# A change to a kernel

A Trainium2 kernel in raw Bass. Each change is traced through the code before it is run; then its result is given, and at the end why.

## The inputs

The reference program's inputs, by name, type and shape:

~~~text
x: float32 [12500, 32]
src: int32 [400000]
dst: int32 [400000]
edge_attr_10: float32 [400000, 10]
edge_attr_3: float32 [400000, 3]
edge_attr_32: float32 [400000, 32]
edge_weight: float32 [400000]
L1_gnn_u: float32 [1, 4]
L1_gnn_m1_g1: float32 [64]
L1_gnn_m1_b1: float32 [64]
L1_gnn_m1_w1: float32 [64, 64]
L1_gnn_m1_c1: float32 [64]
L1_gnn_m1_g2: float32 [64]
L1_gnn_m1_b2: float32 [64]
L1_gnn_m1_w2: float32 [64, 64]
L1_gnn_m1_c2: float32 [64]
L1_gnn_m1_g3: float32 [64]
L1_gnn_m1_b3: float32 [64]
L1_gnn_m1_w3: float32 [64, 64]
L1_gnn_m1_c3: float32 [64]
L1_gnn_m2_g1: float32 [96]
L1_gnn_m2_b1: float32 [96]
L1_gnn_m2_w1: float32 [96, 96]
L1_gnn_m2_c1: float32 [96]
L1_gnn_m2_g2: float32 [96]
L1_gnn_m2_b2: float32 [96]
L1_gnn_m2_w2: float32 [96, 96]
L1_gnn_m2_c2: float32 [96]
L1_gnn_m2_g3: float32 [96]
L1_gnn_m2_b3: float32 [96]
L1_gnn_m2_w3: float32 [96, 32]
L1_gnn_m2_c3: float32 [32]
L2_gnn_w: float32 [4, 32, 32]
L2_gnn_fc_w: float32 [1, 64]
L2_gnn_fc_b: float32 [1]
L2_gnn_bias: float32 [32]
L3_gnn_fc1_w1: float32 [10, 16]
L3_gnn_fc1_w2: float32 [16, 512]
L3_gnn_fc2_w1: float32 [10, 16]
L3_gnn_fc2_w2: float32 [16, 384]
~~~

## The kernel

This version passes the check below. Parts that the changes do not touch are left out, as marked.

~~~python
from contextlib import ExitStack
import numpy as np
import concourse.bass as bass
from concourse import mybir
P = 128
T = 5
SLOTS = 5
N, E, F = 12500, 400000, 32
NB = -(-N // P)
NP = NB * P
GROUPS = E // (P * T)
ITERS = GROUPS // SLOTS
# ... lines 13 to 21 left out
AX = mybir.AxisListType
EPS = 1e-5
SPAN = 16
STRIPS = 3
VT = 294
VR = VT * P
SCAN = VT // STRIPS
LONG = STRIPS * P
assert VR >= NP + E // SPAN and SCAN * STRIPS == VT and SCAN <= P
ONE, FULL = 1, 16
# ... lines 32 to 41 left out
def rep(ap, axis, n):
    a = ap.unsqueeze(axis)
    shape = list(a.shape)
    shape[axis] = n
    return a.broadcast_to(shape)
# ... lines 47 to 78 left out
def half_window_of(nc, eng, m, s, g):
    eng.sem_inc(s["windows"], 1)
# ... lines 81 to 87 left out
    before = further + GROUPS - 1
    dve.wait_ge(s[last], ONE + before + n)
def split_visits_dve(nc, dve, m, s, g, acc, width):
    first, n, further = half_window_of(nc, dve, m, s, g)
    before = further + g
    def add(k, at):
        dve.wait_ge(s["summed"], ONE + before + k + 1)
        dve.wait_ge(s["gained"], ONE + before + k)
        nc.vector.tensor_reduce(m["joined"][:, :], m["ps"][7][:, 0:PIECES * width].rearrange("p (k w) -> p w k", k=PIECES), AX.X, ALU.add
                                ).then_inc(s["added"], 1)
        dve.wait_ge(s["added"], ONE + before + k + 1)
        block = acc[:, bass.ds(at * width, width)]
        nc.vector.tensor_tensor(block, block, m["joined"][:, :], ALU.add).then_inc(s["gained"], 1)
# ... lines 101 to 106 left out
    before = further + g
# ... lines 108 to 141 left out
def stage_windows(nc, m, s):
    with nc.Block() as block:
        @block.vector
        def _(dve):
# ... lines 146 to 155 left out
            dve.wait_ge(s["turned"], ONE + 1)
# ... lines 157 to 190 left out
        def _(pe):
# ... lines 192 to 196 left out
            mm.then_inc(s["turned"], 1)
# ... lines 198 to 212 left out
def turn_keys_pe(nc, m, s, cols):
    for k in range(full_rows(cols)[1]):
# ... lines 215 to 219 left out
        mm.then_inc(s["turned"], 1)
def turn_keys_act(nc, act, m, s, cols):
    whole_tiles, banks = full_rows(cols)
    for k in range(banks):
        act.wait_ge(s["turned"], ONE + k + 1)
# ... lines 225 to 231 left out
        ins.then_inc(s["copied"], 1)
def turn_keys_sp(sp, m, s, cols, to):
    whole_tiles, banks = full_rows(cols)
    sp.wait_ge(s["copied"], ONE + banks)
# ... lines 236 to 272 left out
def stage_setup(nc, m, s):
    with nc.Block() as block:
        @block.sync
        def _(sp):
            sp.dma_start(m["src_int"][:, :], m["src"]).then_inc(s["loaded"], 16)
# ... lines 278 to 300 left out
        def _(dve):
# ... lines 302 to 307 left out
            nc.vector.tensor_scalar(m["before"][:, :], m["ramp"][:, :], m["part"][:, :], None, ALU.is_gt)
# ... lines 309 to 315 left out
            with dve.Fori(0, ITERS) as i:
                for j in range(SLOTS):
# ... lines 318 to 321 left out
                    nc.vector.tensor_tensor(cut(m["hot_high"][j][:, :], t=T), rep(m["high"][:, cols], 2, NB),
                                            rep(m["ramp"][:, 0:NB], 1, T), ALU.is_equal).then_inc(s["hot"], 1)
# ... lines 324 to 330 left out
        def _(pe):
# ... lines 332 to 337 left out
            with pe.Fori(0, ITERS) as i:
                for j in range(SLOTS):
                    pe.wait_ge(s["hot"], ONE + SLOTS * i + j + 1)
                    pe.sem_inc(s["going"], 1)
# ... lines 342 to 357 left out
class Ranks:
# ... lines 359 to 361 left out
    def at(self, i, n):
        return self.per * i + n
# ... lines 364 to 384 left out
    def turn_pe(self, pe, i, n):
# ... lines 386 to 389 left out
        pe.sem_inc(s["going"], 1)
# ... lines 391 to 402 left out
    def look_pe(self, pe, i, n):
# ... lines 404 to 408 left out
        pe.sem_inc(s["going"], 1)
# ... lines 410 to 424 left out
    def place_dve(self, dve, i, n):
        nc, m, s = self.nc, self.m, self.s
        dve.wait_ge(s["rank_picked"], ONE + self.at(i, n) + 1)
        with nc.allow_low_precision(reason="one term of each sum is a whole number below 2 ** 24, the others are zero"):
            nc.vector.tensor_reduce(m["places"][:, self.cols(i, n)], cut(m["picked"][:, :], t=T), AX.X, ALU.add).then_inc(s["rank_placed"], 1)
RANK_SEMS = "rank_hot rank_split rank_low rank_turned rank_looked rank_picked rank_placed"
def stage_convolve(nc, m, s):
    W = F + 1
    x = m["x"][:, :].rearrange("p (b f) -> p b f", f=F)
    ranks = Ranks(nc, m, s, 0, 5, lambda n: m["ps"][RAMP_BANK][:, 0:n])
    def hidden_pe(pe, i, j):
        pe.wait_ge(s["emb_in"][j], 16 * QUARTERS * (i + 1))
        pe.wait_ge(s["bent"], ONE + SLOTS * i + j)
        pe.sem_inc(s["going"], 1)
# ... lines 439 to 449 left out
    with nc.Block() as block:
# ... lines 451 to 515 left out
        def _(pe):
# ... lines 517 to 519 left out
            with pe.Fori(0, ITERS) as i:
                for j in range(SLOTS):
# ... lines 522 to 526 left out
                    pe.wait_ge(s["gathered"][j], 16 * T * (i + 1))
# ... lines 528 to 530 left out
        def _(sp):
# ... lines 532 to 537 left out
            def load(i, j):
                g = SLOTS * i + j
                sp.wait_ge(s["used"][j], ONE + i)
                sp.dma_start(m["index"][j][:, :], m["src"][:, bass.ds(g * T, T)]).then_inc(s["indexed"][j], 16)
# ... lines 542 to 546 left out
            def store(i, j):
# ... lines 548 to 551 left out
                sp.sem_inc(s["going_sp"], 1)
# ... lines 553 to 572 left out
        def _(pool):
            pool.wait_ge(s["stored"], 16)
            with pool.Fori(0, ITERS) as i:
                for j in range(SLOTS):
                    pool.wait_ge(s["indexed"][j], 16 * (i + 1))
                    pool.wait_ge(s["used"][j], ONE + i)
                    pool.sem_inc(s["going"], 1)
                    for t in range(T):
                        nc.gpsimd.indirect_dma_start(
                            out=m["rows"][j][:, t * SPLIT:(t + 1) * SPLIT], out_offset=None, in_=m["split_table"],
                            in_offset=bass.IndirectOffsetOnAxis(ap=m["index"][j][:, t:t + 1], axis=0),
                        ).then_inc(s["gathered"][j], 16)
# ... lines 585 to 638 left out
def stage_edges_first(nc, m, s):
# ... lines 640 to 643 left out
    with nc.Block() as block:
        @block.sync
        def _(sp):
            sp.dma_start(m["x_table"].rearrange("(b p) f -> p b f", p=P), x).then_inc(s["stored"], 16)
            for k, name in enumerate(("m1_w1", "m1_c1", "m1_g1", "m1_b1")):
                sp.dma_start(m["sb_" + name][:, :], m[name]).then_inc(s["weights"], 16)
            def load(i, j):
                g = SLOTS * i + j
                sp.wait_ge(s["turned"][j], ONE + i)
                sp.dma_start(m["index"][j][:, :], m["src"][:, bass.ds(g * T, T)]).then_inc(s["indexed"][j], 16)
# ... lines 654 to 666 left out
        def _(pool):
            pool.wait_ge(s["stored"], 16)
            with pool.Fori(0, ITERS) as i:
                for j in range(SLOTS):
                    pool.wait_ge(s["indexed"][j], 16 * (i + 1))
                    pool.wait_ge(s["turned"][j], ONE + i)
                    pool.sem_inc(s["going"], 1)
                    for t in range(T):
                        nc.gpsimd.indirect_dma_start(
                            out=m["rows"][j][:, t * C2:t * C2 + F], out_offset=None, in_=m["x_table"],
                            in_offset=bass.IndirectOffsetOnAxis(ap=m["index"][j][:, t:t + 1], axis=0),
                        ).then_inc(s["gathered"][j], 16)
        @block.vector
        def _(dve):
# ... lines 681 to 700 left out
            def flip(i, j):
                k = j % 2
                dve.wait_ge(s["turned"][j], ONE + i + 1)
                dve.wait_ge(s["multiplied"], ONE + (SLOTS * i + max(j - 1, 0)))
# ... lines 705 to 726 left out
        def _(act):
            roots_act(nc, act, s, 1, m["bn"][0:C2, 1:2])
            act.wait_ge(s["biased"], ONE + 1)
            with act.Fori(0, ITERS) as i:
                for j in range(SLOTS):
                    g = SLOTS * i + j
                    act.wait_ge(s["multiplied"], ONE + g + 1)
# ... lines 734 to 742 left out
        def _(pe):
# ... lines 744 to 753 left out
            def turn(i, j):
                pe.wait_ge(s["gathered"][j], 16 * T * (i + 1))
                pe.wait_ge(s["attr_in"][j], 16 * (i + 1))
                pe.wait_ge(s["flipped"], ONE + SLOTS * i + j)
                pe.sem_inc(s["going"], 1)
# ... lines 759 to 761 left out
                mm.then_inc(s["turned"][j], 1)
            def multiply(i, j):
# ... lines 764 to 766 left out
                pe.sem_inc(s["going"], 1)
                flipped = m["flipped"][j % 2]
                nc.tensor.matmul(m["ps"][4][0:H, :], m["w"][0:C2, 0:H], flipped[:, 0:512], start=True, stop=True)
                nc.tensor.matmul(m["ps"][5][0:H, 0:P], m["w"][0:C2, 0:H], flipped[:, 512:],
                                 start=True, stop=True).then_inc(s["multiplied"], 1)
# ... lines 772 to 800 left out
def stage_edges_second(nc, m, s):
    W = H + 1
# ... lines 803 to 805 left out
    there = lambda i, j, ahead: not isinstance(i, int) or 0 <= SLOTS * i + j + ahead < GROUPS
    at = lambda i, j, ahead: (i + (j + ahead) // SLOTS, (j + ahead) % SLOTS)
# ... lines 808 to 818 left out
    def products_pe(pe, i, j):
# ... lines 820 to 823 left out
        pe.sem_inc(s["going"], 1)
# ... lines 825 to 974 left out
def stage_nodes(nc, m, s):
    W = H + 1
    SW = SLAB * P
    with nc.Block() as block:
# ... lines 979 to 989 left out
        def _(act):
            roots_act(nc, act, s, 1, m["bn3"][0:H, 1:2])
            with act.Fori(0, SLABS) as i:
                act.wait_ge(s["turned"], ONE + i)
# ... lines 994 to 1017 left out
        def _(dve):
# ... lines 1019 to 1033 left out
            with dve.Fori(0, SLABS) as i:
                dve.wait_ge(s["turned"], ONE + i + 1)
# ... lines 1036 to 1087 left out
        def _(pe):
# ... lines 1089 to 1093 left out
            with pe.Fori(0, SLABS) as i:
                pe.wait_ge(s["slab"], ONE + i + 1)
                pe.wait_ge(s["flipped"], ONE + i)
                pe.sem_inc(s["going"], 1)
# ... lines 1098 to 1101 left out
                mm.then_inc(s["turned"], 1)
                pe.wait_ge(s["flipped"], ONE + i + 1)
                pe.wait_ge(s["agg_out"], ONE + i)
                pe.sem_inc(s["going"], 1)
# ... lines 1106 to 1108 left out
            for layer in range(3):
# ... lines 1110 to 1118 left out
                with pe.Fori(0, NCHUNKS) as c:
                    cols = bass.ds(c * CHUNK, CHUNK)
                    pe.wait_ge(s["lifted"], ONE + layer * NCHUNKS + c)
                    pe.sem_inc(s["going"], 1)
# ... lines 1123 to 1129 left out
            with pe.Fori(0, SLABS) as i:
                pe.wait_ge(s["slab"], ONE + SLABS + i + 1)
                pe.wait_ge(s["added"], ONE + i)
                pe.sem_inc(s["going"], 1)
# ... lines 1134 to 1137 left out
def stage_attention_tables(nc, m, s):
    with nc.Block() as block:
# ... lines 1140 to 1159 left out
        def _(pe):
# ... lines 1161 to 1166 left out
            with pe.Fori(0, SLABS) as i:
                pe.wait_ge(s["slab"], ONE + i + 1)
                pe.wait_ge(s["flipped"], ONE + i)
                pe.sem_inc(s["going"], 1)
# ... lines 1171 to 1173 left out
                mm.then_inc(s["turned"], 1)
                pe.wait_ge(s["flipped"], ONE + i + 1)
                pe.wait_ge(s["logits_out"], ONE + i)
                pe.sem_inc(s["going"], 1)
# ... lines 1178 to 1192 left out
        def _(act):
            with act.Fori(0, SLABS) as i:
                act.wait_ge(s["turned"], ONE + i)
                nc.scalar.copy(m["x_slab"][:, :], m["x"][:, bass.ds(i * SLAB * F, SLAB * F)]).then_inc(s["slab"], 1)
                act.wait_ge(s["turned"], ONE + i + 1)
# ... lines 1198 to 1201 left out
        def _(dve):
# ... lines 1203 to 1246 left out
            turned = m["ps"][4][:, 0:STRIPS * SCAN].rearrange("p (c q) -> p q c", q=SCAN)
            by_strip = lambda a: a[:, :].rearrange("p (q c) -> p q c", c=STRIPS)
            link(nc.vector.tensor_copy(by_strip(m["row_keys"]), turned))
# ... lines 1250 to 1260 left out
def stage_attention_scatter(nc, m, s):
# ... lines 1262 to 1266 left out
    def turned_further_dve(dve, i, j):
        _, n, further = half_window_of(nc, dve, m, s, SLOTS * i + j)
        dve.wait_ge(s["key_in"][j], 16 * (i + 1))
        with dve.If(n > 1):
# ... lines 1271 to 1275 left out
            dve.sem_inc(s["going_dve"], 1)
    def rows_dve(dve, i, j):
# ... lines 1278 to 1281 left out
        for k, (first, last) in enumerate(OF_BANK):
            whole = banks(j, k)[:, 0:(last - first) * OWN].rearrange("p (t k c) -> p t c k", k=PIECES, c=XA)
            ins = nc.vector.tensor_reduce(rows[:, first:last, :], whole, AX.X, ALU.add)
        ins.then_inc(s["joined"], 1)
    def own_pe(pe, i, j):
# ... lines 1287 to 1289 left out
        if not (isinstance(i, int) and g < 2):
            pe.wait_ge(s["joined"], ONE + g - 1)
        pe.sem_inc(s["going"], 1)
# ... lines 1293 to 1296 left out
        with pe.If(n > 1), pe.Fori(1, n) as k:
            w = nc.s_assert_within(first + k, 0, HALF_WINDOWS - 1, skip_runtime_bounds_check_because="visits end in the last window")
            pe.wait_ge(s["more_turned"], ONE + further + k)
            pe.sem_inc(s["going"], 1)
# ... lines 1301 to 1304 left out
    with nc.Block() as block:
        @block.sync
        def _(sp):
            def load(i, j):
                g = SLOTS * i + j
                if not (isinstance(i, int) and g < 3):
                    sp.wait_ge(s["joined"], ONE + g - 1)
                sp.sem_inc(s["going_sp"], 1)
# ... lines 1313 to 1339 left out
        def _(pool):
            with pool.Fori(0, ITERS) as i:
                for j in range(SLOTS):
                    pool.wait_ge(s["joined"], ONE + SLOTS * i + j + 1)
                    pool.wait_ge(s["place_now"][j], ONE + i + 1)
                    pool.sem_inc(s["going_pool"], 1)
                    for t in range(T):
                        nc.gpsimd.indirect_dma_start(
                            out=m["rows_dram"], out_offset=bass.IndirectOffsetOnAxis(ap=m["place_now"][j][:, t:t + 1], axis=0),
                            in_=m["rows"][j][:, t * XA:(t + 1) * XA], in_offset=None,
# ... lines 1350 to 1358 left out
def stage_attention_weigh(nc, m, s):
# ... lines 1360 to 1366 left out
    def weigh(eng, j, first, last):
        v, first, last = first // SPAN, first % SPAN, (last - 1) % SPAN + 1
        return eng.tensor_tensor(m["weighed"][j][:, v * SPAN * HF:(v + 1) * SPAN * HF].rearrange("p (h f e) -> p e h f", h=HEADS, f=F)[:, first:last],
                                 rep(of_tiles(j)[:, v, first:last, 0:F], 2, HEADS), rep(logits(j)[:, v, first:last], 3, F), ALU.mult)
    def tops_dve(dve, i, j):
        n = VSLOTS * i + j
        dve.wait_ge(s["row_in"][j], 16 * (i + 1))
        nc.vector.tensor_reduce(of_heads(m["most"][j][:, :]), of_tiles(j)[:, :, :, F:XA].rearrange("p v e h -> p v h e"), AX.X, ALU.max
                                ).then_inc(s["most"], 1)
        dve.wait_ge(s["own_in"][j], 16 * VG * (i + 1))
        for v in range(VG):
            ins = nc.vector.tensor_tensor(logits(j)[:, v], of_tiles(j)[:, v, :, F:XA], rep(m["own"][j][:, v * HEADS:(v + 1) * HEADS], 1, SPAN), ALU.add)
# ... lines 1379 to 1388 left out
        for v in range(VG):
            ins = nc.vector.tensor_tensor(logits(j)[:, v], logits(j)[:, v], rep(m["tops"][:, bass.ds(n * VH + v * HEADS, HEADS)], 1, SPAN), ALU.subtract)
        ins.then_inc(s["shifted"], 1)
    def sums_dve(dve, i, j):
# ... lines 1393 to 1395 left out
        nc.vector.tensor_reduce(of_heads(now("totals", n)), logits(j).rearrange("p v e h -> p v h e"), AX.X, ALU.add).then_inc(s["totalled"], 1)
# ... lines 1397 to 1399 left out
        nc.vector.tensor_reduce(m["vec"][j][:, :].rearrange("p (v w) -> p v w", v=VG),
                                m["weighed"][j][:, :].rearrange("p (v w e) -> p v w e", v=VG, w=HF), AX.X, ALU.add).then_inc(s["summed"], 1)
    with nc.Block() as block:
# ... lines 1403 to 1411 left out
        def _(pool):
            def owns(i, j):
                pool.wait_ge(s["source_now"][j], ONE + i + 1)
                pool.wait_ge(s["rows_free"][j], ONE + i)
                pool.sem_inc(s["going_pool"], 1)
                for v in range(VG):
                    nc.gpsimd.indirect_dma_start(
                        out=m["own"][j][:, v * HEADS:(v + 1) * HEADS], out_offset=None, in_=m["own_dram"],
                        in_offset=bass.IndirectOffsetOnAxis(ap=m["source_now"][j][:, v:v + 1], axis=0),
                    ).then_inc(s["own_in"][j], 16)
            def part(i, j):
# ... lines 1423 to 1426 left out
            with pool.Fori(0, VITERS - 1) as i:
                for j in range(VSLOTS):
                    part(i, j)
# ... lines 1430 to 1432 left out
            for j in range(VSLOTS):
                part(VITERS - 1, j)
# ... lines 1435 to 1477 left out
def stage_attention_tops(nc, m, s):
# ... lines 1479 to 1481 left out
    def widen(link, most, keys, before, after, same, length):
        d = 1
        while d < length:
            link(nc.vector.tensor_tensor(same[:, d:length], keys[:, d:length], keys[:, 0:length - d], ALU.not_equal))
            link(nc.vector.tensor_scalar(same[:, d:length], same[:, d:length], -BIG, None, ALU.mult))
            apart = rep(same[:, d:length], 1, HEADS) if len(most.shape) == 3 else same[:, d:length]
# ... lines 1488 to 1493 left out
    with nc.Block() as block:
        @block.vector
        def _(dve):
            link = Chain(dve, s["step"])
            dve.wait_ge(s["turned"], ONE + 1)
# ... lines 1499 to 1529 left out
        def _(pe):
# ... lines 1531 to 1533 left out
            mm.then_inc(s["turned"], 1)
# ... lines 1535 to 1553 left out
def stage_attention_unite(nc, m, s):
    W = HF + HEADS
# ... lines 1556 to 1558 left out
    def scale_dve(dve, i, j):
# ... lines 1560 to 1565 left out
        for v in range(VG):
            nc.vector.tensor_scalar(m["hot"][j][:, v * 2 * P:(v + 1) * 2 * P], m["ramp_two"][:, :], m["row_keys"][:, bass.ds(n * VG + v, 1)], None, ALU.is_equal)
            nc.vector.tensor_tensor(rows[:, v, 0:HF].rearrange("p (h f) -> p h f", f=F),
                                    m["vec"][j][:, v * HF:(v + 1) * HF].rearrange("p (h f) -> p h f", f=F), rep(factors[:, v], 2, F), ALU.mult)
        nc.vector.tensor_tensor(rows[:, :, HF:W], now("totals", n).rearrange("p (v h) -> p v h", h=HEADS), factors, ALU.mult
                                ).then_inc(s["scaled"], 1)
    def add_dve(dve, i, j):
        n = VSLOTS * i + j
        dve.wait_ge(s["summed"], ONE + n + 1)
        for v in range(VG):
            dve.sem_inc(s["windows"], 1)
            word = dve.value_load(m["first_row"][0:1, bass.ds(n * VG + v, 1)], min_val=0, max_val=NB - 1)
            b = nc.s_assert_within(word, 0, NB - 1, skip_runtime_bounds_check_because="a block's number")
            blocks = m["acc"][:, bass.ds(b * W, 2 * W)]
            dve.wait_ge(s["added"], ONE + n * VG + v)
            nc.vector.tensor_tensor(blocks, blocks, sums(j, v), ALU.add).then_inc(s["added"], 1)
    def products_pe(pe, i, j):
# ... lines 1583 to 1586 left out
        pe.sem_inc(s["going"], 1)
# ... lines 1588 to 1592 left out
    with nc.Block() as block:
        @block.sync
        def _(sp):
# ... lines 1596 to 1601 left out
            with sp.Fori(1, VITERS) as i:
                for j in range(VSLOTS):
                    sp.wait_ge(s["scaled"], ONE + VSLOTS * (i - 1) + j + 1)
                    sp.sem_inc(s["going_sp"], 1)
# ... lines 1606 to 1610 left out
        def _(dve):
# ... lines 1612 to 1628 left out
            with dve.Fori(0, SLABS) as i:
                dve.wait_ge(s["turned"], ONE + i)
                sums = m["acc"][:, bass.ds(i * SLAB * W, SLAB * W)].rearrange("p (b w) -> p b w", w=W)
                for h in range(HEADS):
                    ins = nc.vector.tensor_tensor(
                        m["slab"][:, :].rearrange("p (b f) -> p b f", b=SLAB)[:, :, h * F:(h + 1) * F],
                        sums[:, :, h * F:(h + 1) * F],
                        rep(m["total"][:, bass.ds(i * SLAB * HEADS, SLAB * HEADS)].rearrange("p (b h) -> p b h", h=HEADS)[:, :, h], 2, F),
# ... lines 1637 to 1643 left out
            link(nc.vector.tensor_tensor(cubed(m["x"]), cubed(m["x"]), rep(m["sb_bias"][:, :], 1, NB), ALU.add))
            layer_norm(nc, dve, link, s, 1, cubed(m["x"]), cubed(m["tmp"]), m["mean"][:, :], m["root"][:, :])
        @block.scalar
        def _(act):
            with act.Fori(0, SLABS) as i:
                act.wait_ge(s["turned"], ONE + i + 1)
# ... lines 1650 to 1654 left out
        def _(pe):
# ... lines 1656 to 1662 left out
            with pe.Fori(0, SLABS) as i:
                pe.wait_ge(s["slab"], ONE + i + 1)
                pe.wait_ge(s["flipped"], ONE + i)
                pe.sem_inc(s["going"], 1)
                for b in range(SLAB):
                    mm = nc.tensor.transpose(m["ps"][b // 4][:, b % 4 * P:(b % 4 + 1) * P], m["slab"][:, b * P:(b + 1) * P], m["ident"][:, :])
                mm.then_inc(s["turned"], 1)
                pe.wait_ge(s["flipped"], ONE + i + 1)
                pe.wait_ge(s["result_out"], ONE + i)
                pe.sem_inc(s["going"], 1)
# ... lines 1673 to 1676 left out
U8, K16 = 8, 16
EMB = 10
SCALE1 = 1.0 / (EMB ** 0.5 * K16 ** 0.5 * (4 * U8) ** 0.5)
SCALE2 = 1.0 / (EMB ** 0.5 * K16 ** 0.5 * (2 * U8) ** 0.5)
# ... lines 1681 to 1696 left out
def stage_directions(nc, m, s):
    with nc.Block() as block:
        @block.sync
        def _(sp):
# ... lines 1701 to 1710 left out
            for dotted in range(2):
                for u in range(U8):
                    rows = m["w_second"][K16 * u:K16 * (u + 1), 4 * U8 * dotted:4 * U8 * (dotted + 1)]
                    for k in range(2):
                        part = m["conv_w2"][:, (1 - k) * P:(2 - k) * P].rearrange("k (o e n) -> k o e n", e=2, n=U8)[:, :, dotted, u]
                        sp.dma_start(rows[:, k * U8:(k + 1) * U8], part, allow_slow_non_contiguous=True).then_inc(s["weights"], 16)
                    part = m["conv_w2"][:, 256 + 64 * dotted:320 + 64 * dotted].rearrange("k (o n) -> k o n", n=U8)[:, :, u]
                    sp.dma_start(rows[:, 2 * U8:3 * U8], part, allow_slow_non_contiguous=True).then_inc(s["weights"], 16)
# ... lines 1719 to 1721 left out
            sp.dma_start(m["x_table"].rearrange("(b p) f -> p b f", p=P), m["tmp"][:, :].rearrange("p (b f) -> p b f", f=F)).then_inc(s["stored"], 16)
# ... lines 1723 to 1726 left out
        def _(dve):
# ... lines 1728 to 1737 left out
            link(nc.vector.tensor_scalar(m["part_at"][:, :], m["starts"][:, :], m["part"][:, :], None, ALU.add))
# ... lines 1739 to 1750 left out
            link(nc.vector.tensor_reduce(m["length"][:, :], m["squared"][:, 0:COLS * 3].rearrange("p (c k) -> p c k", k=3), AX.X, ALU.add))
            reciprocal_root(nc, dve, link, s, 1, m["length"][:, :])
            link(nc.vector.tensor_tensor(dirs, dirs, rep(m["length"][:, :], 2, 3), ALU.mult))
# ... lines 1754 to 1760 left out
            link(nc.vector.tensor_copy(m["unit_int"][:, P:P + 1], m["part"][:, :]))
# ... lines 1762 to 1766 left out
            link(nc.vector.tensor_copy(place, m["part"][:, :]))
# ... lines 1768 to 1774 left out
def stage_tensor_product(nc, m, s):
    W = F
    CHUNKS = 4
    blocks = lambda: m["u"][:, :].rearrange("p (t b w) -> p t b w", t=T, b=4)
    axes = lambda j: m["axes"][j][:, :].rearrange("p (t c) -> p t c", c=3)
# ... lines 1780 to 1789 left out
    def at(i, j, off):
        return i + (j + off) // SLOTS, (j + off) % SLOTS
    def there(i, j, off):
        return not isinstance(i, int) or 0 <= SLOTS * i + j + off < GROUPS
    def hot(g, k):
        return nc.vector.scalar_tensor_tensor(cut(m["onehot_more"][:, :], t=T), rep(m["keys"][:, bass.ds(T * g, T)], 2, P),
                                              m["starts"][:, bass.ds(k, 1)], rep(m["ramp"][:, :], 1, T), ALU.subtract, ALU.is_equal)
    def words_of(eng, g):
        eng.sem_inc(s["windows"], 1)
        word = eng.value_load(m["window"][32:33, bass.ds(g, 1)], min_val=0, max_val=2 ** 30)
        block = lambda v: nc.s_assert_within(v, 0, HALF_WINDOWS - 1, skip_runtime_bounds_check_because="a half window's number")
        visits = lambda v: nc.s_assert_within(v, 0, NB, skip_runtime_bounds_check_because="a group's visits")
        return block(word & 255), visits((word >> 15) & 127), block(word >> 22), visits((word >> 8) & 127)
    def turn_words(eng, i, j):
        g = SLOTS * i + j
        if isinstance(i, int) and not 0 <= g < GROUPS:
# ... lines 1806 to 1816 stand in the diff
        if again:
            sp.wait_ge(s["gated"], ONE + g - SLOTS + 1)
        sp.dma_start(m["key_row"][j % 3][:, :], key_row_of(m, g, "dst_rows")).then_inc(s["key_in"][j], 16)
        sp.dma_start(m["axes"][j][:, :], m["dirs_dram"][:, bass.ds(g * 3 * T, 3 * T)]).then_inc(s["axes_in"][j], 16)
        sp.dma_start(m["strength"][j][:, :], m["edge_weight"][:, bass.ds(g * T, T)]).then_inc(s["axes_in"][j], 16)
        if again:
            sp.wait_ge(s["doubled"], ONE + CHUNKS * (g - SLOTS + 1))
        for k, name in enumerate(("h1", "h2")):
            sp.dma_start(m[name][j][:, :],
                         m["hidden_dram"][bass.ds(g, 1), K16 * k:K16 * (k + 1), :].rearrange("g h e -> (g h) e").unsqueeze(0).broadcast_to([U8, K16, T * P])
                         ).then_inc(s["hidden_in"][j], 16)
        if again:
# ... lines 1829 to 1834 stand in the diff
        rows = m["rows_x"][j][:, :].rearrange("p (t b w) -> p t b w", t=T, b=4)
        nc.scalar.copy(blocks()[:, :, :, K16:K16 + U8], rows).then_inc(s["copied"][j], 1)
    def act_hot(act, i, j):
        g = SLOTS * i + j
        act.wait_ge(s["hot_in"][j], 16 * (i + 1))
        if not (isinstance(i, int) and g < 2):
            act.wait_ge(s["first_summed"], ONE + g - 1)
        nc.scalar.copy(m["onehot"][j % 3][:, :], m["hot_half"][j][:, :]).then_inc(s["hot_whole"], 1)
    def act_flip(act, i, j, half):
        act.wait_ge(s["turned"], ONE + 2 * (SLOTS * i + j) + half + 1)
# ... lines 1845 to 1854 left out
    def act_turn(act, i, j):
# ... lines 1856 to 1864 left out
            act_tanh(act, *at(i, j, -2))
        if there(i, j, 1):
            act_flip(act, *at(i, j, 1), 1)
        if there(i, j, 0):
            act_units(act, i, j, 1)
        if there(i, j, -1):
# ... lines 1871 to 1890 stand in the diff
            dve.wait_ge(s["hidden_in"][j], 32 * (i + 1))
        for pair in range(2):
            dve.wait_ge(s["brackets"], ONE + CHUNKS * (SLOTS * i + j) + 2 * half + pair + 1)
            nc.vector.tensor_tensor(m["first"][2 * half + pair][:, :].rearrange("p (k e) -> p k e", k=2), bank_pair(4 + 2 * pair, width),
                                    rep(m["h1"][j][:, columns(half)], 1, 2), ALU.mult).then_inc(s["weighted"], 1)
    def dve_second(dve, i, j, half):
        width = HALVES[half][1]
        for pair in range(2):
            dve.wait_ge(s["spread"], ONE + CHUNKS * (SLOTS * i + j) + 2 * half + pair + 1)
            nc.vector.tensor_tensor(m["second"][pair][:, :].rearrange("p (k e) -> p k e", k=2)[:, :, columns(half)],
                                    bank_pair(4 + 2 * pair, width), rep(m["h2"][j][:, columns(half)], 1, 2),
                                    ALU.mult).then_inc(s["doubled"], 1)
    def dve_totals(dve, i, j):
        g = SLOTS * i + j
        r, out = axes(j), returned()
# ... lines 1906 to 1909 left out
        dve.wait_ge(s["prepared"], ONE + (min(g + 4, GROUPS) if isinstance(i, int) else g + 4))
        nc.vector.tensor_tensor(along, out[:, :, 1:4, 0:K16], rep(r, 3, K16), ALU.mult).then_inc(s["along"], 1)
        nc.vector.tensor_tensor(vectors, rep(out[:, :, 0, K16:K16 + U8], 2, 3), rep(r, 3, U8), ALU.mult).then_inc(s["vector_parts"], 1)
        dve.wait_ge(s["along"], ONE + g + 1)
        nc.vector.tensor_reduce(summed, along.rearrange("p t c w -> p t w c"), AX.X, ALU.add).then_inc(s["totalled"], 1)
        dve.wait_ge(s["vector_parts"], ONE + g + 1)
        nc.vector.tensor_tensor(vectors, vectors, out[:, :, 1:4, K16:K16 + U8], ALU.add).then_inc(s["vectored"], 1)
        dve.wait_ge(s["totalled"], ONE + g + 1)
        nc.vector.tensor_tensor(cut(m["unbounded"][:, :], t=T), summed, out[:, :, 0, 0:K16], ALU.add).then_inc(s["summed_up"], 1)
    def dve_bound(dve, i, j):
# ... lines 1920 to 1922 left out
        nc.vector.tensor_tensor(rows[:, :, 0:K16], cut(m["bounded"][:, :], t=T), rep(m["strength"][j][:, :], 2, K16),
                                ALU.mult).then_inc(s["gated"], 1)
    def dve_rows(dve, i, j):
# ... lines 1926 to 1929 left out
        nc.vector.tensor_tensor(rows[:, :, K16:ST].rearrange("p t (w c) -> p t c w", c=3),
                                m["vectors"][:, :].rearrange("p (t c w) -> p t c w", t=T, c=3),
                                rep(rows[:, :, 0:U8], 2, 3), ALU.mult).then_inc(s["edge_rows"], 1)
    def dve_turned_further(dve, i, j, n):
        def turned(k):
            return nc.vector.tensor_scalar(m["turned_more"][:, :], m["key_row"][j % 3][:, :], m["part_at"][:, k], None, ALU.is_equal)
        with dve.If(n > 1):
            _, visits, further = half_window_of(nc, dve, m, s, SLOTS * i + j)
            dve.wait_ge(s["key_in"][j], 16 * (i + 1))
            turned(slice(1, 2)).then_inc(s["more_turned"], 1)
            with dve.If(visits > 2), dve.Fori(2, visits) as k:
                dve.wait_ge(s["more_owned"], ONE + further + k - 1)
                turned(bass.ds(k, 1)).then_inc(s["more_turned"], 1)
            dve.wait_ge(s["more_owned"], ONE + further + visits - 1)
            dve.sem_inc(s["going_dve"], 1)
# ... lines 1945 to 1957 left out
        add = dve_add
# ... lines 1959 to 1967 left out
    def dve_turn(dve, i, j):
# ... lines 1969 to 1972 left out
        if there(i, j, 1):
            dve_front(dve, *at(i, j, 1))
# ... lines 1975 to 1982 left out
        if there(i, j, -3):
            dve_further_visits(dve, *at(i, j, -3), n)
        if there(i, j, -2):
            dve_bound(dve, *at(i, j, -2))
            dve_rows(dve, *at(i, j, -2))
        if there(i, j, 0):
# ... lines 1989 to 1994 stand in the diff
        for chunk in range(CHUNKS):
            if chunk % 2 == 0 and not (isinstance(i, int) and g == 0):
                pe.wait_ge(s["doubled"], ONE + CHUNKS * (g - 1) + 2 * half + chunk // 2 + 1)
            rows = slice(32 * ((chunk - 1) % 4), 32 * ((chunk - 1) % 4) + 32)
            mm = nc.tensor.matmul(m["ps"][4 + chunk][:, 0:HALVES[half][1]], m["w_tensor"][rows, chunk * P:(chunk + 1) * P],
                                  m["u_turned"][j % 3][rows, columns(half)], start=True, stop=True)
# ... lines 2001 to 2040 left out
    def pe_turn_inputs(pe, i, j, half):
        g = SLOTS * i + j
        pe.wait_ge(s["prepared"], ONE + g + 1)
# ... lines 2044 to 2047 left out
        mm.then_inc(s["turned"], 1)
# ... lines 2049 to 2066 left out
    def pe_further_visits(pe, i, j, n):
        with pe.If(n > 1):
# ... lines 2069 to 2072 left out
            pe.sem_inc(s["going"], 1)
# ... lines 2074 to 2077 left out
    def pe_own(pe, i, j, first):
# ... lines 2079 to 2083 left out
        pe.sem_inc(s["going"], 1)
# ... lines 2085 to 2088 left out
    def pe_own_further(pe, i, j, n):
        g = SLOTS * i + j
        of_block = lambda b: m["x_pieces"][:, bass.ds(b * OWN, OWN)]
        with pe.If(n > 1):
            begin, visits, further = half_window_of(nc, pe, m, s, g)
            with pe.Fori(1, visits) as k:
                b = nc.s_assert_within(begin + k, 0, HALF_WINDOWS - 1, skip_runtime_bounds_check_because="visits end in the last window")
                pe.wait_ge(s["more_turned"], ONE + further + k)
                pe.sem_inc(s["going"], 1)
# ... lines 2098 to 2127 left out
            pe_brackets(pe, *at(i, j, 1), 0)
        if there(i, j, -2):
            pe_first_visit(pe, *at(i, j, -2))
        if there(i, j, 2):
            pe_own_further(pe, *at(i, j, 2), n_ahead)
    with nc.Block() as block:
# ... lines 2134 to 2143 stand in the diff
            sp.wait_ge(s["finished"], ONE + 1)
            sp.dma_start(m["out"], m["x"][:, :]).then_inc(s["stored"], 16)
# ... lines 2146 to 2161 stand in the diff
            act_turn(act, -1, SLOTS - 1)
            for j in range(SLOTS):
                act_turn(act, 0, j)
            with act.Fori(0, (ITERS - 2) // ROUNDS) as r:
                for i in rounds_of(r):
                    for j in range(SLOTS):
# ... lines 2168 to 2170 left out
            for j in range(3):
                act_turn(act, ITERS, j)
            roots_act(nc, act, s, 1, m["root"][:, :])
        @block.vector
        def _(dve):
            nc.vector.memset(m["acc"][:, :], 0.0).then_inc(s["added_up"], 1)
# ... lines 2177 to 2182 stand in the diff
            with dve.Fori(0, (ITERS - 2) // ROUNDS) as r:
                for i in rounds_of(r):
                    for j in range(SLOTS):
                        dve_turn(dve, i, j)
            for j in range(SLOTS):
                dve_turn(dve, ITERS - 1, j)
# ... lines 2189 to 2217 left out
def build(nc, d):
    with ExitStack() as ctx:
        m = dict(d)
        m["hidden_dram"] = nc.dram_tensor("hidden_dram", (GROUPS, 2 * K16, T * P), F32, kind="Internal").ap()
# ... lines 2222 to 2240 left out
        def sems(stage, plain, slotted=""):
# ... lines 2242 to 2245 left out
            def sem(name, slot=""):
# ... lines 2247 to 2251 left out
                elif name not in FROM_ZERO:
                    nc.sync.sem_inc(taken[-1], ONE)
# ... lines 2254 to 2265 left out
        sb("part", 1); sb("scrap", 64, I32, parts=1); sb("ramp", P); sb("starts", NB); sb("ident", P); sb("before", P); sb("ones", P); sb("attr_sum", 2 * F)
# ... lines 2267 to 2275 left out
        with ExitStack() as scope:
# ... lines 2277 to 2298 left out
            with ExitStack() as turns:
                hot_tiles(turns, BF16)
                with ExitStack() as inner:
# ... lines 2302 to 2304 left out
                    stage_windows(nc, m, sems("window", "loaded step extremes turned counted prefixed tabled stored"))
                with ExitStack() as inner:
# ... lines 2307 to 2309 left out
                    stage_keys(nc, m, sems("keys", "loaded step keyed worded stored turned copied key_out"))
                with ExitStack() as inner:
                    m["rows"] = [inner.enter_context(nc.sbuf_tensor(f"rows{j}", [P, T * SPLIT], BF16)) for j in range(SLOTS)]
                    m["index"] = [inner.enter_context(nc.sbuf_tensor(f"index{j}", [P, T], I32)) for j in range(SLOTS)]
# ... lines 2314 to 2318 left out
                    sb("w_hidden", 2 * K16, into=inner); sb("x_split", NB * SPLIT, BF16, into=inner); sb("joined", WIDE, into=inner)
                    rank_tiles(inner, RANKED[0])
                    stage_convolve(nc, m, sems("conv", RANK_SEMS + " to_root rooted going going_sp step cleared scaled gained stored windows first_hot more_hot summed added all_added halves_in "
                                               "weights_in scaled_hidden bent", "gathered indexed used emb_in hidden hidden_out key_in hot_turned hot_out turned_out src_row_in"))
            with ExitStack() as inner:
# ... lines 2324 to 2326 left out
                slots("rows", T * C2); slots("index", T, I32); slots("a1", T * P, parts=H)
# ... lines 2328 to 2332 left out
                stage_edges_first(nc, m, sems("first", RANK_SEMS + " step to_root rooted going stored weights node_sums totals rowed columns folded shifted biased multiplied flipped lifted a1_made counted", "gathered indexed turned attr_in a1_out src_row_in"))
            ranking.close()
            with ExitStack() as inner:
                slots("rows", T * H); slots("pieces", T * PIECES * (H + 1), BF16); slots("a1", T * P, parts=H + 1)
                sb("square_acc", T * H, into=inner); sb("lift2", T * H, into=inner); sb("rest", T * H, into=inner); sb("joined", H + 1, into=inner)
# ... lines 2338 to 2342 left out
        with ExitStack() as inner:
# ... lines 2344 to 2358 left out
            stage_nodes(nc, m, sems("nodes", "step to_root rooted going weights cleared turned slab product bent lifted biased turned_back summed totals folded w3_made w3_out flipped agged agg_out measured shifted added unmarked marked numbered scattered"))
# ... lines 2360 to 2364 left out
        with ExitStack() as scope:
            sb("row_pieces", HALF_WINDOWS * PIECES * XA, BF16, into=scope); sb("part_at", NB, into=scope)
            with ExitStack() as inner:
# ... lines 2368 to 2372 left out
                stage_attention_tables(nc, m, sems(
                    "tables", "weights stored step vectors_made vectors_out slab flipped going turned logits logits_out own_done marked halves_in "
                    "last_made last_turned carried carry_turned keyed keys_turned"))
            with ExitStack() as inner:
# ... lines 2377 to 2381 left out
                stage_attention_scatter(nc, m, sems("att_scatter", "going going_sp going_dve going_pool windows owned joined more_owned more_turned",
                                                    "turned_in key_in place_now scattered"))
        with ExitStack() as inner:
# ... lines 2385 to 2387 left out
            stage_attention_weigh(nc, m, sems("att_weigh", "going_pool most sums owned bent topped shifted exped weighed pool_weighed totalled summed",
                                              "row_in own_in source_now rows_free vec_out"))
        with ExitStack() as inner:
# ... lines 2391 to 2395 left out
            stage_attention_tops(nc, m, sems("att_tops", "step turned edged edges_turned rowed edges_back fallen turned_back made"))
        with ExitStack() as inner:
            W = HF + HEADS
# ... lines 2399 to 2402 left out
            stage_attention_unite(nc, m, sems("att_unite", "to_root rooted weights step going going_sp slab turned flipped result result_out windows numbered scaled summed added",
                                              "vec_in"))
        attention.close()
        with ExitStack() as scope:
# ... lines 2407 to 2416 left out
            with ExitStack() as inner:
                for name, cols, dt in (("index", T, I32), ("axes", T * 3, F32), ("strength", T, F32), ("h1", T * P, F32), ("h2", T * P, F32), ("rows_x", T * F, F32),
# ... lines 2419 to 2425 left out
                for name, cols in (("u", T * P), ("outputs", T * P), ("dots", T * 48), ("summed", T * K16),
                                   ("unbounded", T * K16), ("bounded", T * K16), ("vectors", T * 24)):
                    sb(name, cols, into=inner)
                m["along"] = m["dots"]
                sb("acc", HALF_WINDOWS * F, into=inner)
                stage_tensor_product(nc, m, sems(
                    "tp", "hot_whole halves_in all_added going_sp going_dve joined owned more_owned more_turned step to_root rooted finished stored added_up going going_pool multiplied prepared turned flipped brackets weighted "
                    "unit_sums units_out spread doubled contracted outputs_out returned along vector_parts totalled vectored summed_up bounded gated edge_rows "
                    "windows first_summed first_added more_hot summed added", "gathered indexed axes_in hidden_in copied key_in hot_in turned_in"))
# ... lines 2435 to 2437 left out
def laid_out(x, src, dst, edge_attr_10, edge_attr_3, edge_attr_32, edge_weight, **w):
# ... lines 2439 to 2445 left out
    out = dict(
        x_in=np.ascontiguousarray(x_in.reshape(NB, P, F).transpose(1, 0, 2).reshape(P, -1)),
        src=by_group(src), dst=by_group(dst), pairs=by_group(np.stack([src, dst], 1)),
        src_rows=np.ascontiguousarray(np.asarray(src).reshape(GROUPS, P, T).transpose(0, 2, 1).reshape(GROUPS, -1)),
# ... lines 2450 to 2464 left out
    t1 = np.asarray(w["L3_gnn_fc1_w2"]).reshape(K16, 4, 2 * U8, U8).transpose(1, 2, 3, 0)
    big = np.zeros((P, 4, U8, K16), np.float32)
# ... lines 2467 to 2471 left out
    t2 = np.asarray(w["L3_gnn_fc2_w2"]).reshape(K16, 6, U8, U8).transpose(0, 1, 3, 2)
    out["conv_w2"] = np.ascontiguousarray(np.concatenate(
        [np.concatenate([t2[:, 0], t2[:, 1]], 2).reshape(K16, -1), np.concatenate([t2[:, 2], t2[:, 3]], 2).reshape(K16, -1),
         t2[:, 4].reshape(K16, -1), t2[:, 5].reshape(K16, -1)], 1))
    out["conv_hidden"] = np.ascontiguousarray(np.concatenate([w["L3_gnn_fc1_w1"], w["L3_gnn_fc2_w1"]], 1))
    return {k: np.ascontiguousarray(v) for k, v in out.items()}
_INTERNAL = dict(sorted_pairs=((E, 2), I32), x_table=((NP, F), F32), window_dram=((GROUPS, 1), I32),
# ... lines 2479 to 2493 left out
~~~

## The check

Each version is built for the chip and then run in the instruction-level simulator with its race detector on. The run must end, and the outputs must be finite and agree with the reference within bounds. A version can fail by a data race, a semaphore race, a deadlock, NaN or inf, wrong values, a read of memory that it has not written, or a refusal by the build. The simulator fills memory that was never written with NaN and refuses most reads of bytes that still belong to an earlier tile. The race detector takes semaphore waits and drains, with what follows from them, as order. Queue order serves between TensorE's matmuls and transposes, except in the row-tile case below; on another engine it does not order a compute instruction's write after an earlier compute instruction's read, whatever the distance. It also counts as data races, when nothing orders them, two engines on one PSUM bank and 32-partition quadrant, reads included; two matmuls from different row tiles of one tiling mode into one bank and quadrant; and two Pool instructions in which different Q7 cores both read or both write the same 16 partitions, the cores being counted from each operand's start partition. A wait on an engine's compute instruction covers its earlier compute instructions. Most reads of SBUF or PSUM bytes last written under another tensor's name are refused, padding included.

## Change 1, to the kernel above

~~~diff
--- before.py
+++ after.py
@@ -1806,11 +1806,13 @@
             first, n, _ = half_window_of(nc, eng, m, s, g + 2 if g < 0 else g - 3)
             return first, n, first, n
         return words_of(eng, g)
+    def sp_index(sp, i, j):
+        sp.wait_ge(s["copied"][j], ONE + i)
+        sp.dma_start(m["index"][j][:, :], m["src"][:, bass.ds((SLOTS * i + j) * T, T)]).then_inc(s["indexed"][j], 16)
     def sp_group(sp, i, j, again):
         g = SLOTS * i + j
-        if again:
-            sp.wait_ge(s["copied"][j], ONE + i)
-        sp.dma_start(m["index"][j][:, :], m["src"][:, bass.ds(g * T, T)]).then_inc(s["indexed"][j], 16)
+        if there(i, j, 2) and (again or j >= SLOTS - 2):
+            sp_index(sp, *at(i, j, 2))
         if again or j >= 3:
             sp.wait_ge(s["owned"], ONE + g - 1)
         sp.dma_start(m["hot_turned"][j % 3][:, :], m["turned_dram"][bass.ds(g, 1)].rearrange("g p e -> (g p) e")).then_inc(s["turned_in"][j], 16)
@@ -1829,6 +1831,28 @@
             sp.wait_ge(s["hot_whole"], ONE + g - SLOTS + 1)
             sp.sem_inc(s["going_sp"], 1)
         sp.dma_start(m["hot_half"][j][:, :], m["hot_dram"][bass.ds(g, 1)].rearrange("g p e -> (g p) e")).then_inc(s["hot_in"][j], 16)
+    def pool_gather(pool, i, j):
+        pool.wait_ge(s["indexed"][j], 16 * (i + 1))
+        pool.wait_ge(s["copied"][j], ONE + i)
+        pool.sem_inc(s["going_pool"], 1)
+        for t in range(T):
+            nc.gpsimd.indirect_dma_start(
+                out=m["rows_x"][j][:, t * F:(t + 1) * F], out_offset=None, in_=m["x_table"],
+                in_offset=bass.IndirectOffsetOnAxis(ap=m["index"][j][:, t:t + 1], axis=0),
+            ).then_inc(s["gathered"][j], 16)
+    def pool_prepare(pool, i, j):
+        g = SLOTS * i + j
+        u, r = blocks(), axes(j)
+        part = m["dots"][:, :].rearrange("p (t c w) -> p t c w", t=T, c=3)
+        pool.wait_ge(s["copied"][j], ONE + i + 1)
+        pool.wait_ge(s["axes_in"][j], 32 * (i + 1))
+        pool.wait_ge(s["joined"], ONE + g + 1)
+        nc.gpsimd.tensor_tensor(part, u[:, :, 0:3, K16:2 * K16], rep(r, 3, K16), ALU.mult).then_inc(s["multiplied"], 1)
+        nc.gpsimd.tensor_tensor(u[:, :, 0:3, 0:K16], rep(u[:, :, 3, K16:2 * K16], 2, 3), rep(r, 3, K16), ALU.mult).then_inc(s["multiplied"], 1)
+    def pool_turn(pool, i, j):
+        if there(i, j, 3):
+            pool_gather(pool, *at(i, j, 3))
+        pool_prepare(pool, i, j)
     def act_inputs(act, i, j):
         act.wait_ge(s["gathered"][j], 16 * T * (i + 1))
         act.wait_ge(s["turned"], ONE + 2 * (SLOTS * i + j))
@@ -1871,20 +1895,16 @@
             act_hot(act, *at(i, j, -1))
         if there(i, j, 2):
             act_inputs(act, *at(i, j, 2))
-    def dve_front(dve, i, j):
-        g = SLOTS * i + j
-        u, r = blocks(), axes(j)
-        part = m["dots"][:, :].rearrange("p (t c w) -> p t c w", t=T, c=3)
-        dve.wait_ge(s["copied"][j], ONE + i + 1)
+    def dve_join(dve, i, j):
+        g = SLOTS * i + j
         dve.wait_ge(s["owned"], ONE + g + 1)
+        dve.wait_ge(s["turned"], ONE + 2 * g)
         nc.vector.tensor_reduce(m["u"][:, :].rearrange("p (b w) -> p b w", w=F)[:, :, K16 + U8:F],
                                 m["ps"][0][:, 0:T * OWN].rearrange("p (b k w) -> p b w k", k=PIECES, w=U8), AX.X, ALU.add).then_inc(s["joined"], 1)
-        dve.wait_ge(s["joined"], ONE + g + 1)
-        dve.wait_ge(s["axes_in"][j], 32 * (i + 1))
-        nc.vector.tensor_tensor(part, u[:, :, 0:3, K16:2 * K16], rep(r, 3, K16), ALU.mult).then_inc(s["multiplied"], 1)
-        nc.vector.tensor_tensor(u[:, :, 0:3, 0:K16], rep(u[:, :, 3, K16:2 * K16], 2, 3), rep(r, 3, K16), ALU.mult)
-        dve.wait_ge(s["multiplied"], ONE + g + 1)
-        nc.vector.tensor_reduce(u[:, :, 3, 0:K16], part.rearrange("p t c w -> p t w c"), AX.X, ALU.add).then_inc(s["prepared"], 1)
+    def dve_front(dve, i, j):
+        g = SLOTS * i + j
+        dve.wait_ge(s["multiplied"], ONE + 2 * (g + 1))
+        nc.vector.tensor_reduce(blocks()[:, :, 3, 0:K16], m["dots"][:, :].rearrange("p (t c w) -> p t w c", t=T, c=3), AX.X, ALU.add).then_inc(s["prepared"], 1)
     def dve_first(dve, i, j, half):
         width = HALVES[half][1]
         if half == 0:
@@ -1989,6 +2009,7 @@
             dve_second(dve, i, j, 0)
         if there(i, j, 2):
             dve_turned_further(dve, *at(i, j, 2), n_ahead)
+            dve_join(dve, *at(i, j, 2))
     def pe_brackets(pe, i, j, half):
         g = SLOTS * i + j
         pe.wait_ge(s["flipped"], ONE + 2 * g + half + 1)
@@ -2134,10 +2155,14 @@
         @block.sync
         def _(sp):
             for j in range(SLOTS):
+                sp_index(sp, 0, j)
+            for j in range(SLOTS):
                 sp_group(sp, 0, j, False)
-            with sp.Fori(1, ITERS) as i:
+            with sp.Fori(1, ITERS - 1) as i:
                 for j in range(SLOTS):
                     sp_group(sp, i, j, True)
+            for j in range(SLOTS):
+                sp_group(sp, ITERS - 1, j, True)
             sp.wait_ge(s["all_added"], ONE + 1)
             sp.dma_start(m["tmp"][HALF_P:P, :], m["acc"][0:HALF_P, NB * W:HALF_WINDOWS * W]).then_inc(s["halves_in"], 16)
             sp.dma_start(m["tmp"][0:HALF_P, W:NB * W], m["acc"][HALF_P:P, NB * W:(HALF_WINDOWS - 1) * W]).then_inc(s["halves_in"], 16)
@@ -2146,16 +2171,15 @@
             sp.wait_ge(s["stored"], 16)
         @block.gpsimd
         def _(pool):
-            with pool.Fori(0, ITERS) as i:
+            for j in range(3):
+                pool_gather(pool, 0, j)
+            for j in range(SLOTS):
+                pool_turn(pool, 0, j)
+            with pool.Fori(1, ITERS - 1) as i:
                 for j in range(SLOTS):
-                    pool.wait_ge(s["indexed"][j], 16 * (i + 1))
-                    pool.wait_ge(s["copied"][j], ONE + i)
-                    pool.sem_inc(s["going_pool"], 1)
-                    for t in range(T):
-                        nc.gpsimd.indirect_dma_start(
-                            out=m["rows_x"][j][:, t * F:(t + 1) * F], out_offset=None, in_=m["x_table"],
-                            in_offset=bass.IndirectOffsetOnAxis(ap=m["index"][j][:, t:t + 1], axis=0),
-                        ).then_inc(s["gathered"][j], 16)
+                    pool_turn(pool, i, j)
+            for j in range(SLOTS):
+                pool_turn(pool, ITERS - 1, j)
         @block.scalar
         def _(act):
             act_inputs(act, 0, 0)
@@ -2177,6 +2201,7 @@
             dve.wait_ge(s["added_up"], ONE + 1)
             _, n, _ = half_window_of(nc, dve, m, s, 0)
             dve_turned_further(dve, 0, 0, n)
+            dve_join(dve, 0, 0)
             dve_turn(dve, -1, SLOTS - 1)
             for j in range(SLOTS):
                 dve_turn(dve, 0, j)
~~~

### Trace

1. The hunks, in order.
   - `sp_index` is new, and `sp_group` now loads the index two groups ahead: `index[j]`, `copied[j]`, `indexed[j]`.
   - `pool_gather`, `pool_prepare` and `pool_turn` are new on Pool: `rows_x[j]`, `dots`, `u`, `axes[j]`, and semaphores `going_pool`, `gathered`, `multiplied`, `joined`.
   - `dve_front` is split. `dve_join` reads bank 0 and writes columns 24:32 of each 32-wide block of `u`. `dve_front` keeps only the reduce of `dots`. `multiplied` now rises twice a group.
   - `dve_turn` ends with `dve_join` for two groups ahead.
   - The SP loop gets an index prologue and a peeled last trip.
   - The Pool loop becomes three gathers plus peeled first and last trips.
   - The DVE prologue gains `dve_join(dve, 0, 0)`.

2. Are all groups covered once? GROUPS = 400000/640 = 625 and ITERS = 125.
   - Index: the prologue loads 0 to 4. `sp_group(0,3)` and `(0,4)` load 5 and 6. The middle trips i = 1..123 load 7 to 621. The last trip, g = 620 + j with g + 2 < 625, loads 622 to 624.
   - Gather: 0, 1, 2, then turns 0 to 621 issue 3 to 624. In the last trip only j = 0 and 1 pass `there(i, j, 3)`.
   - Join: 0 in the prologue, 1 in turn -1 (`at(-1, 4, 2)` = (0,1)), and turn t joins t+2.
   All counts close.

3. Index reuse. Group 5 goes into `index[0]` after `copied[0] >= ONE + 1`. That is ACT's copy of group 0, behind `gathered[0] >= 80`, so all five gathers have finished with the index. The next increment of `indexed[j]` is issued only after this chain, which includes Pool's wait on the previous value. The gather's write of `rows_x[j]` keeps its `copied[j] >= ONE + i`. No race here.

4. Are the Pool operands legal? Each has 128 partitions from 0 and free dims [5,3,16]; `rep` gives zero steps. All are SBUF; `u` and `dots` are allocated with `sb`, `axes[j]` is a slot tile, and no PSUM operand appears. The two-source layout takes three-dimensional patterns. `K16:2*K16` is 16:32, inside the width 32. `dots` has T * 48 = 240 columns = 5*3*16. Every operand starts at partition 0, so each Q7 core stays on its own 16 partitions. `going_pool` and `multiplied` are both in the "tp" list. Legal.

5. Who fills `u` before Pool reads 16:32? ACT writes 16:24, then `.then_inc(s["copied"][j], 1)`; Pool waits `copied[j] >= ONE + i + 1`. DVE writes 24:32 with `joined`; Pool waits `ONE + g + 1`. Axes wait for 32 * (i + 1), both DMAs of that slot. The second product reads block 3 at 16:32 and writes blocks 0:3 at 0:16, disjoint from everything the first reads, so the two need no order between them.

6. Can Pool overwrite `u` while TensorE still transposes g-1? `dve_join(g)` waits `turned >= ONE + 2 * g`, so both halves of g-1 are done, and Pool waits on that join. The DVE front's write to block 3 comes later on an engine that has met the same wait. ACT's write for g waits the same `turned` count; the transpose of g-1 waited `prepared >= ONE + g`, whose reduce waited `multiplied >= ONE + 2*g`, so Pool's reads of g-1 are finished. The join's own write at 24:32 is likewise behind `dve_front` of g-1, earlier in the same turn. All directions are ordered.

7. The removed waits. `dve_front` lost its waits on `copied`, `axes_in`, `owned` and `joined`. The transpose of g needs ACT's columns: it waits `prepared`, which follows `multiplied`, which follows Pool's wait on `copied`. Transitive order counts. `multiplied >= ONE + 2*(g+1)` needs both products of g and cannot be reached by g+1, whose join comes after this front in DVE order.

8. `m["along"] = m["dots"]`: does Pool now collide with `dve_totals`? The totals of group g write `along` after `prepared >= ONE + g + 4`, so they follow the fronts through g+3, and the next Pool write is for g+4. With g = t-2 the wait is met by `dve_front` of t+1, in turn t. Pool's write for t+2 needs `joined` of t+2, the last statement of turn t. The placement of the totals call is in left-out lines, but the count t+2 fits turn t, and the DVE join stands after everything else of that turn. The `tensor_reduce` that reads `along` is thus earlier on DVE, and a wait on an engine's compute instruction covers its earlier compute instructions. In the other direction, `dve_front` waited for Pool's writes before the totals overwrite them. Near the end `min(g + 4, GROUPS)` caps the count at 625, which `prepared` reaches; no Pool write follows. Closed.

9. Axes reuse: SP reloads `axes[j]` for g after `gated >= ONE + g - 4`, that is, group g-5 gated. That DVE instruction follows the front of g-5, which followed Pool's reads. Closed.

10. Bank 0. The join of t+2 reads 480 columns after `owned >= ONE + t + 3`. If further visits exist, `dve_turned_further` just before it ended with `more_owned >= ONE + further + visits - 1`. The next own product's wait stands in left-out lines; `joined` now rises earlier than before but still after the read. The former read came one turn later, so the contents were already held over this interval. No new conflict shows.

11. Is there a cycle? DVE at the end of turn t needs both transposes of t+1 and the own product of t+2. The transposes need `prepared` of t+1, made earlier in turn t. ACT's `act_inputs` of t+2 waits for the same transposes at its turn's end. `pe_brackets` of t+1, half 0, at the end of TensorE's turn needs `doubled` of group t half 0, which DVE issues before the join; `pe_own_further` of t+2 pairs with the DVE block before the join. The left-out TensorE lines fix where the second transpose stands, but ACT flips half 1 of t+1 in turn t.

12. Pool and SP in that cycle: `pool_prepare(t+1)` stands behind the gather of t+4, which needs its index from the start of `sp_group(t+2)`. SP by then has needed `gated` of t-4 (DVE turn t-2), `owned` through t-1 and `copied` of t-1 (ACT turn t-3). All precede the DVE front of turn t. At the start, `sp_group(0,4)` waits for `copied[1]`, hence the transpose of group 0; that needs group 0's axes, already loaded, and `dve_join(0,0)`, issued in the prologue. Pool's gather of 3 before `prepare(0)` uses an index from the prologue. No cycle is found.

13. Weighing: no fault was found. The riskiest new access is Pool's write to `dots` beside `along`, closed by `pool.wait_ge(s["joined"], ONE + g + 1)` with the join last in the DVE turn. The remaining doubt is the left-out TensorE turn order. The forecast is that the version passes.

Verdict before the run: it passes the check (chance of passing: 85 in 100).

### Result

The version passed the check. It also gave the right result on a Trainium2 chip.

## Why change 1 passed

A near version deadlocked:

~~~text
DeadlockException: Deadlock detected!
simulate(): machine quiescent with 8 timeline(s) still parked — deadlock:
  Core 0: PE waits for DVE, DVE waits for PL, PL waits for SP, SP waits for PE.
  The program has branches, so an instruction said to be still to come may never run.
  Core 0: PE is stuck at I-19189 (EventSemaphore, just before kernel.py:2066): tp_prepared (Sem118) is 1 and must be >= 2. DVE I-13235 (TensorReduce, kernel.py:1905) would add 1, but DVE is stuck at it; 24 more instructions would add to it.
[cut]
~~~

From that version to this one:

~~~diff
--- before.py
+++ after.py
@@ -1807,9 +1807,11 @@
             return first, n, first, n
         return words_of(eng, g)
+    def sp_index(sp, i, j):
+        sp.wait_ge(s["copied"][j], ONE + i)
+        sp.dma_start(m["index"][j][:, :], m["src"][:, bass.ds((SLOTS * i + j) * T, T)]).then_inc(s["indexed"][j], 16)
     def sp_group(sp, i, j, again):
         g = SLOTS * i + j
-        if again:
-            sp.wait_ge(s["copied"][j], ONE + i)
-        sp.dma_start(m["index"][j][:, :], m["src"][:, bass.ds(g * T, T)]).then_inc(s["indexed"][j], 16)
+        if there(i, j, 2) and (again or j >= SLOTS - 2):
+            sp_index(sp, *at(i, j, 2))
         if again or j >= 3:
             sp.wait_ge(s["owned"], ONE + g - 1)
@@ -1849,6 +1851,6 @@
         nc.gpsimd.tensor_tensor(u[:, :, 0:3, 0:K16], rep(u[:, :, 3, K16:2 * K16], 2, 3), rep(r, 3, K16), ALU.mult).then_inc(s["multiplied"], 1)
     def pool_turn(pool, i, j):
-        if there(i, j, 4):
-            pool_gather(pool, *at(i, j, 4))
+        if there(i, j, 3):
+            pool_gather(pool, *at(i, j, 3))
         pool_prepare(pool, i, j)
     def act_inputs(act, i, j):
@@ -2154,8 +2156,12 @@
         def _(sp):
             for j in range(SLOTS):
+                sp_index(sp, 0, j)
+            for j in range(SLOTS):
                 sp_group(sp, 0, j, False)
-            with sp.Fori(1, ITERS) as i:
+            with sp.Fori(1, ITERS - 1) as i:
                 for j in range(SLOTS):
                     sp_group(sp, i, j, True)
+            for j in range(SLOTS):
+                sp_group(sp, ITERS - 1, j, True)
             sp.wait_ge(s["all_added"], ONE + 1)
             sp.dma_start(m["tmp"][HALF_P:P, :], m["acc"][0:HALF_P, NB * W:HALF_WINDOWS * W]).then_inc(s["halves_in"], 16)
@@ -2166,5 +2172,5 @@
         @block.gpsimd
         def _(pool):
-            for j in range(4):
+            for j in range(3):
                 pool_gather(pool, 0, j)
             for j in range(SLOTS):
~~~

Moving the preparation to Pool puts it behind the gather in Pool's program order, so group 0's transposes hang on an index load for a later group.

In the near version, `pool_turn` for group 0 first gathers group 4. That index is loaded by the fifth `sp_group`, behind the fourth's `sp.wait_ge(s["owned"], ONE + g - 1)`; with g = 3 this needs groups 0 and 1 owned. The message has PE stuck before group 0's transpose: `tp_prepared` is 1 and must reach 2. DVE is stuck at the TensorReduce I-13235, which needs Pool's two `multiplied` increments. The cycle PE, DVE, Pool, SP closes there. The cut message does not name the Pool and SP waits; by the printed code they can only be `indexed[4]` and this `owned`, since the earlier indices and group 0's axes are loaded before any SP wait.

The passing version gathers three ahead, and `sp_index(sp, 0, j)` loads indices 0 to 4 before any `sp_group`. From turn 2 on, Pool's turn t needs index t+3, which stands at the start of `sp_group` t+1, from turn 3 on behind an `owned` wait reaching only group t-2.

By the code, either the index prologue with its two-group lead or the shorter gather lead removes this edge; neither was run alone. The shorter gather lead alone would leave another cycle: index t+3 would stand behind `sp_group` t+2, whose `gated` wait needs group t-3, and DVE bounds that group only after the front of t in the same turn. The rule comes from the code: each queue stops at an unmet wait, so nothing behind it may be needed to meet it. In the kernel before the change DVE did the products, so Pool's gather for a later group held up no earlier group's preparation.

The trace in hindsight. Step 12 decided it: the gather of group 3 before `prepare(0)` has an index from the prologue, and the index for t+4 stands at the start of `sp_group(t+2)`, behind `owned` only through t-1. Step 8 assumes where the totals call stands and step 11 where the transposes stand in TensorE's turn; both are left out. The 480 columns of step 10 rest on a value of `PIECES` that is not printed. The simulator pass settles, for the checker, the TensorE order doubted in step 13 and the `along`/`dots` alias; the correct chip result is separate evidence.

To carry over. When work that feeds a pipeline moves onto a queue that also prefetches, trace the first trip: the prefetch ahead of it must not need a load that stands behind a wait on that work's own result.
